# Splitting the attention masking between VectorE and GpSimd, inside the skewed chunk pipeline

A Trainium2 kernel in raw Bass, reviewed for correctness before it was run.

## The reference

~~~python
import numpy as np
import jax
import jax.numpy as jnp
def _softmax(x, axis=-1):
    return jax.nn.softmax(x, axis=axis)
def _gelu(x):
    return jax.nn.gelu(x, approximate=True)
def _silu(x):
    return jax.nn.silu(x)
def _sigmoid(x):
    return jax.nn.sigmoid(x)
def _layernorm(x, axis=-1, eps=1e-05):
    m = jnp.mean(x, axis=axis, keepdims=True)
    v = jnp.var(x, axis=axis, keepdims=True)
    return (x - m) / jnp.sqrt(v + eps)
def _scatter_add(tgt, idx, src, axis=0):
    return tgt.at[idx].add(src)
def _segment_sum(src, seg, n):
    return jax.ops.segment_sum(src, seg, n)
kernel_name = 'mk_sandwich_d1_jaxref_r4_b61a87'
def setup_inputs(seed: int=0):
    np.random.seed(seed)
    _w = jnp.asarray
    def _L0_attn_setup():
        import jax, jax.numpy as jnp
        import numpy as np
        N_IN = 256
        KSIZE = 31
        PAD_L = 30
        HEADS = 16
        key = jax.random.key(seed)
        k1, k2 = jax.random.split(key)
        B, T, C = (2, 512, N_IN)
        x = jax.random.normal(k1, (B, T, C), dtype=jnp.float32)
        w_lin = jax.random.normal(k2, (HEADS * KSIZE, C), dtype=jnp.float32) * (1.0 / np.sqrt(C))
        return {'x': x, 'w_lin': w_lin}
    _L0_attn_in = _L0_attn_setup()
    def _L0_ffn_setup():
        import jax, jax.numpy as jnp
        import numpy as np
        HIDDEN = 256
        MOE_FF = 128
        SHARED_FF = 704
        NUM_EXPERTS = 16
        TOP_K = 2
        NORM_TOPK = True
        key = jax.random.key(seed)
        ks = jax.random.split(key, 8)
        s = 0.02
        return {'layer_input': jax.random.normal(ks[0], (1, 512, HIDDEN), dtype=jnp.float32), 'gate_w': jax.random.normal(ks[1], (NUM_EXPERTS, HIDDEN), dtype=jnp.float32) * s, 'w_gate_up': jax.random.normal(ks[2], (NUM_EXPERTS, HIDDEN, 2 * MOE_FF), dtype=jnp.float32) * s, 'w_down': jax.random.normal(ks[3], (NUM_EXPERTS, MOE_FF, HIDDEN), dtype=jnp.float32) * s, 'shared_w_gate': jax.random.normal(ks[4], (SHARED_FF, HIDDEN), dtype=jnp.float32) * s, 'shared_w_up': jax.random.normal(ks[5], (SHARED_FF, HIDDEN), dtype=jnp.float32) * s, 'shared_w_down': jax.random.normal(ks[6], (HIDDEN, SHARED_FF), dtype=jnp.float32) * s, 'shared_gate_w': jax.random.normal(ks[7], (1, HIDDEN), dtype=jnp.float32) * s}
    _L0_ffn_in = _L0_ffn_setup()
    _d = {'L0_attn_x': _L0_attn_in['x'], 'L0_attn_w_lin': _L0_attn_in['w_lin'], 'L0_ffn_gate_w': _L0_ffn_in['gate_w'], 'L0_ffn_w_gate_up': _L0_ffn_in['w_gate_up'], 'L0_ffn_w_down': _L0_ffn_in['w_down'], 'L0_ffn_shared_w_gate': _L0_ffn_in['shared_w_gate'], 'L0_ffn_shared_w_up': _L0_ffn_in['shared_w_up'], 'L0_ffn_shared_w_down': _L0_ffn_in['shared_w_down'], 'L0_ffn_shared_gate_w': _L0_ffn_in['shared_gate_w']}
    _x0 = _d['L0_attn_x']
    _d['L0_attn_x'] = jax.random.normal(jax.random.fold_in(jax.random.key(seed), 1), (4, 2048, 256), dtype=_x0.dtype)
    del _x0
    return _d
def reference(L0_attn_x, L0_attn_w_lin, L0_ffn_gate_w, L0_ffn_w_gate_up, L0_ffn_w_down, L0_ffn_shared_w_gate, L0_ffn_shared_w_up, L0_ffn_shared_w_down, L0_ffn_shared_gate_w):
    def _L0_attn_ref(x, w_lin):
        import jax, jax.numpy as jnp
        import numpy as np
        N_IN = 256
        KSIZE = 31
        PAD_L = 30
        HEADS = 16
        B, T, C = x.shape
        H, K, P = (HEADS, KSIZE, PAD_L)
        R = C // H
        w = jnp.einsum('btc,fc->btf', x, w_lin).reshape(B, T, H, K)
        w = jax.nn.softmax(w.astype(jnp.float32), axis=-1).astype(x.dtype)
        w = w.transpose(0, 2, 1, 3)
        t_idx = jnp.arange(T)[:, None]
        s_idx = jnp.arange(T)[None, :]
        kidx = s_idx - t_idx + P
        mask = (kidx >= 0) & (kidx < K)
        kidx_c = jnp.clip(kidx, 0, K - 1)
        we = jnp.take_along_axis(w, jnp.broadcast_to(kidx_c, (B, H, T, T)), axis=-1)
        we = jnp.where(mask, we, jnp.zeros((), dtype=we.dtype))
        xh = x.reshape(B, T, H, R).transpose(0, 2, 1, 3)
        out = jnp.einsum('bhts,bhsr->bhtr', we, xh)
        return out.transpose(0, 2, 1, 3).reshape(B, T, C)
    def _L0_ffn_ref(layer_input, gate_w, w_gate_up, w_down, shared_w_gate, shared_w_up, shared_w_down, shared_gate_w):
        import jax, jax.numpy as jnp
        import numpy as np
        HIDDEN = 256
        MOE_FF = 128
        SHARED_FF = 704
        NUM_EXPERTS = 16
        TOP_K = 2
        NORM_TOPK = True
        B, S, D = layer_input.shape
        x = layer_input.reshape(-1, D)
        N = x.shape[0]
        shared = jax.nn.silu(x @ shared_w_gate.T) * (x @ shared_w_up.T) @ shared_w_down.T
        shared = shared * jax.nn.sigmoid(x @ shared_gate_w.T)
        logits = x @ gate_w.T
        probs = jax.nn.softmax(logits.astype(jnp.float32), axis=-1)
        rw, sel = jax.lax.top_k(probs, TOP_K)
        if NORM_TOPK:
            rw = rw / rw.sum(axis=-1, keepdims=True)
        rw = rw.astype(x.dtype)
        combine = jnp.zeros((N, NUM_EXPERTS), x.dtype).at[jnp.arange(N)[:, None], sel].set(rw)
        gu = jnp.einsum('nd,edf->nef', x, w_gate_up)
        g, h = jnp.split(gu, 2, axis=-1)
        h = jax.nn.silu(g) * h
        expert_out = jnp.einsum('nef,efd,ne->nd', h, w_down, combine)
        out = expert_out + shared
        return out.reshape(B, S, D)
    x = L0_attn_x
    x = x + _layernorm(_L0_attn_ref(_layernorm(x, axis=-1), L0_attn_w_lin), axis=-1)
    x = x + _layernorm(_L0_ffn_ref(_layernorm(x, axis=-1), L0_ffn_gate_w, L0_ffn_w_gate_up, L0_ffn_w_down, L0_ffn_shared_w_gate, L0_ffn_shared_w_up, L0_ffn_shared_w_down, L0_ffn_shared_gate_w), axis=-1)
    return x
_drawn_inputs = setup_inputs
def setup_inputs(seed=0):
    import zlib
    import numpy as np
    out = dict(_drawn_inputs(seed))
    spreads = {}
    factors = {}
    for name, (base, spread) in spreads.items():
        noise = np.random.default_rng([zlib.crc32(name.encode()), seed]).standard_normal(out[name].shape)
        drawn = base * np.exp(spread * noise) if base else spread * noise
        out[name] = jnp.asarray(drawn.astype(out[name].dtype))
    for name, factor in factors.items():
        out[name] = (out[name] * factor).astype(out[name].dtype)
    return out
~~~

## The kernel before

This version read memory that it had not written, or went out of bounds:

~~~text
RuntimeError: Attempt to read data for sbuf tensor mv2 (id: 42) accessed memory that's partially uninitialized
~~~

Parts that the change does not touch are left out, as marked.

~~~python
from contextlib import ExitStack
import concourse.bass as bass
from concourse import mybir
F32 = mybir.dt.float32
F32R = mybir.dt.float32r
U32 = mybir.dt.uint32
I32 = mybir.dt.int32
ALU = mybir.AluOpType
ACT = mybir.ActivationFunctionType
AX = mybir.AxisListType
P = 128
BATCH, SEQ, C = 4, 2048, 256
T = BATCH * SEQ
HEADS, KS, HC = 16, 31, 16
CC = C // P
J = 32
HALVES = 2
NB = T // J // HALVES
NBB = SEQ // J
HS, NG = 4, 4
SLOT_C = C // HS
MW = SLOT_C + HS
CB = 8
NCH = NB // CB
NT = T // P
FF, E, MF = 704, 16, 128
FT = 6
FL = FF - (FT - 1) * P
GW = 18
TOPK = 2
NBLK = T * TOPK // P + E - 1
SLOTS = (NBLK + 1) * P
SPARE = NBLK + 1 + E
PACK, PACK_BITS = 5, 4
EPS = 1e-5
CONSTS = 8 + 4 * HS
# ... lines 37 to 39 left out
def build_program(nc, x, wd, gw, wsh, wdn, we, out):
    first_d = nc.dram_tensor("first_stores", [32, P, 4], F32).ap()
    xn_d = nc.dram_tensor("xn_scratch", [BATCH, NBB + 1, J, C], F32).ap()
    yn_d = nc.dram_tensor("yn_scratch", [NT, P, C], F32).ap()
    ynt_d = nc.dram_tensor("ynt_scratch", [NT, P, CC, P], F32).ap()
    x2_d = nc.dram_tensor("x2_scratch", [NT, P, C], F32).ap()
    sh_d = nc.dram_tensor("shared_scratch", [NT // 2, P, C], F32).ap()
    xg_d = nc.dram_tensor("sorted_rows", [(SPARE + E) * P, C], F32).ap()
    yg_d = nc.dram_tensor("expert_rows", [SLOTS, C], F32).ap()
    with ExitStack() as ctx:
        def sb(name, shape, dt=F32):
            return ctx.enter_context(nc.sbuf_tensor(name, shape, dt))
# ... lines 52 to 61 left out
        pb = [ctx.enter_context(nc.psum_tensor(f"bank{i}", [P, 512], F32)) for i in range(8)]
        top = TopTwo(nc, logits, sb, ctx.enter_context(nc.semaphore("top_step")))
        attention(nc, x, wd, gw, first_d, xn_d, yn_d, ynt_d, x2_d, ident, ones, neg_half, eps, logits, top, pb)
        sems = {n: ctx.enter_context(nc.semaphore("sh_" + n)) for n in Shared.SEMS}
        yt = sb("yt", [P, 2, 4, CC, P])
        cleared = ctx.enter_context(nc.semaphore("cleared"))
# ... lines 68 to 71 left out
        with ExitStack() as inner:
            eh = inner.enter_context(nc.sbuf_tensor("eh", [P, E, 3 * C], F32R))
            el = inner.enter_context(nc.sbuf_tensor("el", [P, E, 3 * C], F32R))
# ... lines 75 to 77 left out
class TopTwo:
    EARLY = NT - 8
# ... lines 80 to 90 left out
    def over_experts(t, n):
        return t[:, :, None].to_broadcast([P, n, E])
    def find(self, ve, lo, hi, pick, rest):
        v, n = self.nc.vector, hi - lo
        lg = self.logits[:, lo:hi, 0:E]
        rv = self.rev[:, None, :].to_broadcast([P, n, E])
        for k in range(TOPK):
            src = lg if k == 0 else rest[:]
            best, which = self.best[:, k, lo:hi], self.which[:, k, lo:hi]
            self.done(ve, v.tensor_reduce(best, src, AX.X, ALU.max))
            self.done(ve, v.tensor_tensor(pick[:], src, self.over_experts(best, n), ALU.is_equal))
            self.done(ve, v.tensor_tensor(pick[:], pick[:], rv, ALU.mult))
            self.done(ve, v.tensor_reduce(which, pick[:], AX.X, ALU.max))
            if k == 0:
                self.done(ve, v.tensor_tensor(pick[:], rv, self.over_experts(which, n), ALU.is_equal))
                self.done(ve, v.scalar_tensor_tensor(rest[:], pick[:], -3e38, lg, ALU.mult, ALU.add))
def skewed(eng, count, *work):
    lead, lag = max(0, *(o for o, _ in work)), max(0, *(-o for o, _ in work))
# ... lines 109 to 112 left out
    U = 4 if count - lead - lag >= 8 else 2
# ... lines 114 to 121 left out
def attention(nc, x, wd, gw, first_d, xn_d, yn_d, ynt_d, x2_d, ident, ones, neg_half, eps, logits, top, pb):
    x_blk = x.rearrange("(h u) (b j) c -> h (u b) j c", h=HALVES, j=J)
    x_nat = x.rearrange("a (n p) c -> (a n) p c", p=P)
    with ExitStack() as ctx:
        def sb(name, shape, dt=F32):
            return ctx.enter_context(nc.sbuf_tensor(name, shape, dt))
        def sem(name):
            return ctx.enter_context(nc.semaphore(name))
# ... lines 130 to 140 left out
        mx = sb("mx", [P, 2, 2, HEADS])
        ew = sb("ew", [P, 2, 2, NG, HS, J])
        probs = sb("probs", [P, NB, NG, J])
        xbd = sb("xbd", [P, 2, CB + 1, MW, NG])
        am = sb("am", [P, 2, NG, CB, 2, J])
        mask = sb("mask", [P, 2, J])
        ot = sb("ot", [P, 2, NG, CB * J])
        xr = sb("xr", [P, 2, 2, C])
        rs = sb("rs", [P, 2, HEADS])
        av = sb("av", [P, 2, 2, C])
        st2 = sb("st2", [P, 2, 2, 6])
        mv2 = sb("mv2", [P, 2, 4, 2])
        rstd2 = sb("rstd2", [P, 2, 4])
        shift2 = sb("shift2", [P, 2, 4])
        x2 = sb("x2", [P, 2, 2, C])
        st3 = sb("st3", [P, 2, 2, 6])
        yn = sb("yn", [P, 2, 2, C])
        ynt = sb("ynt", [P, 2, 2, CC, P])
        gws = sb("gws", [P, CC, GW])
        pick = sb("a_pick", [P, top.EARLY, E])
        rest = sb("a_rest", [P, top.EARLY, E])
        zero = sb("zero", [P, C])
        names = """ve_passed sp_passed w_in w_hi w_lo zeros consts gw_in padded
            x_in0 x_in1 st_ok mv_ok var_ok dev_ok norm_ok xn_ok xn_out0 xn_out1
            psx_full xth_ok xtl_ok psl_full mx_ok sub_ok exp_ok pse_full probs_ok
            xs_in0 xs_in1 am_ok pso_full ot_ok psb_full rs_ok av_ok st2_ok mv2_ok var2_ok dev2_ok norm2_ok
            z_ok xr_in0 xr_in1 x2_ok st3_ok mv3_ok yn_ok psy_full ynt_ok psg_full lg_ok
            x2_out0 x2_out1 yn_out0 yn_out1 ynt_out0 ynt_out1""".split()
        s = {n: sem(n) for n in names}
        block = ctx.enter_context(nc.Block())
        psx, psl, pse = pb[0:2], (pb[2:4], pb[4:6]), pb[6:8]
        pso, psb, psy = (pb[0:2], pb[2:4]), pb[4:6], pb[6:8]
        NPR = J // 2
        xn_rows = xn_d.rearrange("a b j c -> (a b) j c")
        @block.sync
        def _(sp):
            sp.dma_start(wraw[:], wd).then_inc(s["w_in"], 16)
            sp.dma_start(gws[:], gw).then_inc(s["gw_in"], 16)
            sp.wait_ge(s["consts"], CONSTS)
            with sp.Fori(0, HALVES) as h:
                def load_x(i, q):
                    sp.wait_ge(s["xn_ok"], (h * NPR + i) * 2 + 2)
                    sp.dma_start(xt[:, q], x_blk[h, :, bass.ds(i * 2, 2), :]).then_inc(s[f"x_in{q}"], 16)
                def store_xn(i, q):
                    sp.wait_ge(s["xn_ok"], (h * NPR + i) * 2 + 6)
                    for u in range(2):
                        sp.dma_start(xn_d[h * 2 + u, 1:, bass.ds(i * 2, 2), :],
                                     xn[64 * u:64 * u + 64, q]).then_inc(s[f"xn_out{q}"], 16)
                skewed(sp, NPR, (4, load_x), (2, store_xn))
                sp.wait_ge(s["zeros"], 1)
                for u in range(2):
# ... lines 192 to 195 left out
                def load_xs(i, q):
                    n = h * NCH + i
                    sp.wait_ge(s["pso_full"], n + 1)
                    start = h * (2 * (NBB + 1)) + i * CB + i // (NCH // 2)
                    for k in range(HS):
                        sp.dma_start(xbd[32 * k:32 * k + 32, q, :, HC * k:HC * k + HC, :].rearrange("p b r g -> p b (r g)"),
                                     xn_rows[bass.ds(start, CB + 1), :, k * SLOT_C:(k + 1) * SLOT_C].rearrange("b j c -> j b c")
                                     ).then_inc(s[f"xs_in{q}"], 16)
                def load_xr(i, q):
# ... lines 205 to 215 left out
                def store_ynt(i, q):
                    n = h * NCH + i
                    sp.wait_ge(s["ynt_ok"], n * 2 + 2)
                    sp.dma_start(ynt_d[bass.ds(n * 2, 2)].rearrange("n p c t -> p n c t"), ynt[:, q]).then_inc(s[f"ynt_out{q}"], 16)
                skewed(sp, NCH, (2, load_xs), (0, load_xr), (-2, store_x2), (-4, store_yn), (-5, store_ynt))
            for q in range(2):
                for name in ("x2_out", "yn_out", "ynt_out"):
                    sp.wait_ge(s[f"{name}{q}"], HALVES * NCH * 8 + 16)
        @block.gpsimd
        def _(po):
# ... lines 226 to 230 left out
            nc.gpsimd.memset(xbd[:], 0.0).then_inc(s["consts"], 1)
            nc.gpsimd.memset(mask[:], 1.0).then_inc(s["consts"], 1)
            nc.gpsimd.iota(top.iota[:], pattern=[[-1, E]], base=E, channel_multiplier=0).then_inc(s["consts"], 1)
            po.wait_ge(s["zeros"], 1)
# ... lines 235 to 238 left out
            for k in range(HS):
                part = slice(32 * k, 32 * k + 32)
                po.wait_ge(s["consts"], done)
                nc.gpsimd.memset(xbd[part, :, :, SLOT_C + k:SLOT_C + k + 1, :], 1.0).then_inc(s["consts"], 1)
                nc.gpsimd.affine_select(out=mask[part, 0], in_=mask[part, 0], compare_op=ALU.is_ge, fill=0.0, base=-2,
                                        pattern=[[-1, J]], channel_multiplier=1).then_inc(s["consts"], 1)
                nc.gpsimd.affine_select(out=mask[part, 1], in_=mask[part, 1], compare_op=ALU.is_ge, fill=0.0, base=0,
                                        pattern=[[1, J]], channel_multiplier=-1).then_inc(s["consts"], 1)
                done += 3
                po.wait_ge(s["consts"], done)
                nc.gpsimd.affine_select(out=mask[part, 1], in_=mask[part, 1], compare_op=ALU.is_ge, fill=0.0, base=J - 2,
                                        pattern=[[-1, J]], channel_multiplier=1).then_inc(s["consts"], 1)
                done += 1
            po.wait_ge(s["consts"], CONSTS)
            def scales(n, q, mv_, rstd_, shift_, k, lo, hi):
# ... lines 254 to 257 left out
                nc.gpsimd.tensor_tensor(rstd_[:, q, lo:hi], rstd_[:, q, lo:hi], neg_half[:, 0:w], ALU.pow).then_inc(s[f"dev{k}_ok"], 1)
                po.wait_ge(s[f"dev{k}_ok"], n + 1)
                nc.gpsimd.tensor_tensor(shift_[:, q, lo:hi], shift_[:, q, lo:hi], rstd_[:, q, lo:hi], ALU.mult).then_inc(s[f"norm{k}_ok"], 1)
            po.sem_inc(s["x2_ok"], 4)
            with po.Fori(0, HALVES) as h:
                def residual(i, q):
                    n = h * NCH + i
                    po.wait_ge(s[f"xr_in{q}"], (n - q) * 8 + 16)
                    po.wait_ge(s[f"x2_out{q}"], (n - q) * 8 + 16)
                    po.wait_ge(s["yn_ok"], n * 2 + 2)
                    for t in range(2):
                        po.wait_ge(s["z_ok"], n * 2 + t + 1)
                        nc.gpsimd.tensor_tensor(x2[:, q, t], av[:, q, t], xr[:, q, t], ALU.add).then_inc(s["x2_ok"], 1)
                def scales1(i, q):
                    n = h * NPR + i
                    po.wait_ge(s["mv_ok"], n * 2 + 2)
                    scales(n, q, mv, rstd, shift, "", 0, 2)
                def scales23(i, q):
                    fresh, old = not isinstance(i, int) or i < NCH, not isinstance(i, int) or i >= 2
                    if fresh:
                        po.wait_ge(s["mv2_ok"], (h * NCH + i) * 2 + 2)
                    if old:
                        po.wait_ge(s["mv3_ok"], (h * NCH + i - 2) * 2 + 2)
                    scales(h * (NCH + 2) + i, q, mv2, rstd2, shift2, 2, 0 if fresh else 2, 4 if old else 2)
                skewed(po, NPR, (3, scales1))
                skewed(po, NCH, (-2, residual), (-1, scales23))
                for i in range(2):
                    scales23(NCH + i, i)
        @block.vector
        def _(ve):
            for name, places in (("xtl_ok", 2), ("sub_ok", 4), ("av_ok", 2)):
                ve.sem_inc(s[name], places)
            ve.wait_ge(s["w_hi"], 1)
            nc.vector.tensor_tensor(wl[:], wraw[:], wh[:].bitcast(F32), ALU.subtract).then_inc(s["w_lo"], 1)
            with ve.Fori(0, HALVES) as h:
                def spread(i, q):
                    for u in range(2):
                        m = (h * NPR + i) * 2 + u
                        ve.wait_ge(s["psl_full"], m + 5)
                        nc.vector.tensor_reduce(mx[:, q, u], psl[q][u][:].rearrange("p (h r) -> p h r", r=J), AX.X, ALU.max
                                                ).then_inc(s["mx_ok"], 1)
                    for u in range(2):
                        m = (h * NPR + i) * 2 + u
                        ve.wait_ge(s["mx_ok"], m + 1)
                        ve.wait_ge(s["pse_full"], m + 1)
                        nc.vector.tensor_tensor(
                            ew[:, q, u].rearrange("p g k r -> p k g r"),
                            psl[q][u][:].rearrange("p (k g r) -> p k g r", k=HS, g=NG),
                            mx[:, q, u].rearrange("p (k g) -> p k g", k=HS)[:, :, :, None].to_broadcast([P, HS, NG, J]),
                            ALU.subtract).then_inc(s["sub_ok"], 1)
                def low(i, q):
                    for u in range(2):
                        ve.wait_ge(s["xth_ok"], (h * NPR + i) * 2 + u + 1)
                        nc.vector.tensor_tensor(xtl[:, q, u], psx[u][:, 0:C], xth[:, q, u].bitcast(F32),
                                                ALU.subtract).then_inc(s["xtl_ok"], 1)
                def moments(i, q):
                    n = h * NPR + i
                    ve.wait_ge(s[f"x_in{q}"], (n - q) * 8 + 16)
                    for u in range(2):
                        nc.vector.bn_stats(st[:, q, u], xt[:, q, u]).then_inc(s["st_ok"], 1)
                    for u in range(2):
                        wait_apart(ve, s["ve_passed"], s["st_ok"], n * 2 + u + 1)
                        nc.vector.bn_aggr(mv[:, q, u], st[:, q, u]).then_inc(s["mv_ok"], 1)
                skewed(ve, NPR, (-1, spread), (1, low), (3, moments))
                def masked(i, q):
                    n = h * NCH + i
                    ve.wait_ge(s["probs_ok"], (h + 1) * J)
                    ve.wait_ge(s["pso_full"], n + 1)
                    for g in range(NG):
                        nc.vector.tensor_tensor(
                            am[:, q, g],
                            probs[:, bass.ds(i * CB, CB), g, None, :].to_broadcast([P, CB, 2, J]),
                            mask[:, None].to_broadcast([P, CB, 2, J]), ALU.mult).then_inc(s["am_ok"], 1)
                def divided(i, q):
                    for t in range(2):
                        m = (h * NCH + i) * 2 + t
                        pv = psb[t][:, 0:NG * MW].rearrange("p (g w) -> p g w", g=NG)
                        ve.wait_ge(s["psb_full"], m + 1)
                        nc.vector.reciprocal(rs[:, t].rearrange("p (k g) -> p g k", g=NG),
                                             pv[:, :, SLOT_C:MW]).then_inc(s["rs_ok"], 1)
                        ve.wait_ge(s["rs_ok"], m + 1)
                        nc.vector.tensor_tensor(
                            av[:, q, t].rearrange("p (k g r) -> p g k r", k=HS, g=NG),
                            pv[:, :, 0:SLOT_C].rearrange("p g (k r) -> p g k r", k=HS),
                            rs[:, t].rearrange("p (k g) -> p g k", g=NG)[:, :, :, None].to_broadcast([P, NG, HS, HC]),
                            ALU.mult).then_inc(s["av_ok"], 1)
                    for t in range(2):
                        m = (h * NCH + i) * 2 + t
                        ve.wait_ge(s["av_ok"], m + 3)
                        nc.vector.bn_stats(st2[:, q, t], av[:, q, t]).then_inc(s["st2_ok"], 1)
                    for t in range(2):
                        m = (h * NCH + i) * 2 + t
                        wait_apart(ve, s["ve_passed"], s["st2_ok"], m + 1)
                        nc.vector.bn_aggr(mv2[:, q, t], st2[:, q, t]).then_inc(s["mv2_ok"], 1)
                def moments3(i, q):
                    n = h * NCH + i
                    ve.wait_ge(s["norm2_ok"], h * (NCH + 2) + i + 1)
                    for t in range(2):
                        ve.wait_ge(s["x2_ok"], n * 2 + t + 5)
                        nc.vector.bn_stats(st3[:, q, t], x2[:, q, t]).then_inc(s["st3_ok"], 1)
                    for t in range(2):
                        wait_apart(ve, s["ve_passed"], s["st3_ok"], n * 2 + t + 1)
                        nc.vector.bn_aggr(mv2[:, q, 2 + t], st3[:, q, t]).then_inc(s["mv3_ok"], 1)
                skewed(ve, NCH, (1, masked), (-1, divided), (-2, moments3))
            ve.wait_ge(s["consts"], CONSTS)
            top.done(ve, nc.vector.tensor_copy(top.rev[:], top.iota[:]))
# ... lines 364 to 366 left out
        def _(act):
# ... lines 368 to 375 left out
            with act.Fori(0, HALVES) as h:
                def normal(i, q):
# ... lines 378 to 380 left out
                    for u in range(2):
                        nc.scalar.activation(xn[:, q, u].rearrange("p (k r g) -> p k g r", k=HS, g=NG),
                                             xt[:, q, u].rearrange("p (k g r) -> p k g r", k=HS, g=NG), ACT.Identity, scale=rstd[:, q, u:u + 1],
                                             bias=shift[:, q, u:u + 1]).then_inc(s["xn_ok"], 1)
                def high(i, q):
# ... lines 386 to 394 left out
                def keep(i, q):
                    for u in range(2):
                        act.wait_ge(s["pse_full"], (h * NPR + i) * 2 + u + 5)
                        nc.scalar.activation(probs[:, :, :, bass.ds(i * 2 + u, 1)].rearrange("p b g j -> p g b j"),
                                             pse[u][:].rearrange("p (g b j) -> p g b j", g=NG, j=1),
                                             ACT.Copy).then_inc(s["probs_ok"], 1)
                skewed(act, NPR, (-2, keep), (1, high), (-1, exps), (2, normal))
                def put_logits(i, q):
                    for t in range(2):
                        m = (h * NCH + i) * 2 + t
                        act.wait_ge(s["psg_full"], m + 1)
                        nc.scalar.activation(logits[:, bass.ds(m, 1), :], psy[t][:, None, C:C + GW], ACT.Copy).then_inc(s["lg_ok"], 1)
                def centred(i, q):
                    act.wait_ge(s["norm2_ok"], h * (NCH + 2) + i + 1)
                    for t in range(2):
                        nc.scalar.activation(av[:, q, t], av[:, q, t], ACT.Identity, scale=rstd2[:, q, t:t + 1],
                                             bias=shift2[:, q, t:t + 1]).then_inc(s["z_ok"], 1)
                def normal2(i, q):
                    n = h * NCH + i
                    act.wait_ge(s["norm2_ok"], h * (NCH + 2) + i + 3)
                    act.wait_ge(s[f"yn_out{q}"], (n - q) * 8 + 16)
                    for t in range(2):
# ... lines 417 to 425 left out
                def take(i, q):
                    n = h * NCH + i
                    for k in range(2):
                        act.wait_ge(s["pso_full"], n + 3)
                        nc.scalar.activation(ot[0:MW, q, 2 * k:2 * k + 2, :],
                                             pso[q][k][0:MW, :].rearrange("p (g t) -> p g t", g=2), ACT.Copy
                                             ).then_inc(s["ot_ok"], 1)
                skewed(act, NCH, (-6, put_logits), (-2, centred), (-4, normal2), (-5, turned), (0, take))
        @block.tensor
        def _(pe):
            pe.wait_ge(s["consts"], CONSTS)
            pe.wait_ge(s["w_lo"], 1)
            pe.wait_ge(s["gw_in"], 16)
            for name, places in (("psl_full", 4), ("pse_full", 4), ("pso_full", 2)):
                pe.sem_inc(s[name], places)
            with pe.Fori(0, HALVES) as h:
# ... lines 442 to 449 left out
                def taps(i, q):
                    for u in range(2):
                        m = (h * NPR + i) * 2 + u
                        pe.wait_ge(s["xtl_ok"], m + 3)
                        pe.wait_ge(s["sub_ok"], m + 1)
                        k = 0
                        for c in range(CC):
                            for a, w in ((xth, wh), (xth, wl), (xtl, wh)):
                                ins = nc.tensor.matmul(psl[q][u][:], a[:, q, u, c * P:(c + 1) * P],
                                                       w[:, c, :, bass.ds(31 - (i * 2 + u), J)],
                                                       start=(k == 0), stop=(k == 5))
                                k += 1
                        ins.then_inc(s["psl_full"], 1)
                def turn_e(i, q):
                    for u in range(2):
                        pe.wait_ge(s["exp_ok"], (h * NPR + i) * 2 + u + 1)
                        for g in range(NG):
                            ins = nc.tensor.transpose(pse[u][:, g * P:(g + 1) * P],
                                                      ew[:, q, u, g].rearrange("p k r -> p (k r)"), ident[:])
                        ins.then_inc(s["pse_full"], 1)
                skewed(pe, NPR, (-2, turn_e), (1, turn_x), (0, taps))
                def products(i, q, k):
                    n = h * NCH + i
                    pe.wait_ge(s[f"xs_in{q}"], (n - q) * (8 * HS) + 16 * HS)
                    pe.wait_ge(s["am_ok"], (n + 1) * NG)
                    for g in (2 * k, 2 * k + 1):
                        o = pso[q][k][0:MW, (g % 2) * CB * J:(g % 2 + 1) * CB * J]
                        mov = am[:, q, g].rearrange("p b s j -> p (b s j)")
                        for b in range(-1, CB):
                            lo, hi = max(b, 0) * J, min(b + 2, CB) * J
                            m0 = 64 * b + 32 if b >= 0 else 0
                            ins = nc.tensor.matmul(o[:, lo:hi], xbd[:, q, b + 1, :, g], mov[:, m0:m0 + hi - lo],
                                                   start=(g % 2 == 0 and b < 0), stop=(g % 2 == 1 and b == CB - 1),
                                                   skip_group_check=True)
                    if k == 1:
                        ins.then_inc(s["pso_full"], 1)
                def turn_out(i, q):
                    n = h * NCH + i
                    pe.wait_ge(s["ot_ok"], n * 2 + 2)
                    for t in range(2):
                        pe.wait_ge(s["av_ok"], n * 2 + t + 1)
                        for g in range(NG):
                            ins = nc.tensor.transpose(psb[t][:, g * MW:(g + 1) * MW], ot[0:MW, q, g, t * P:(t + 1) * P],
                                                      ident[0:MW, 0:MW])
                        ins.then_inc(s["psb_full"], 1)
                def turn_yn(i, q):
                    for t in range(2):
                        m = (h * NCH + i) * 2 + t
                        pe.wait_ge(s["yn_ok"], m + 5)
# ... lines 499 to 502 left out
                def router(i, q):
                    for t in range(2):
# ... lines 505 to 508 left out
                        ins.then_inc(s["psg_full"], 1)
                skewed(pe, NCH, (0, lambda i, q: products(i, q, 0)), (-1, turn_out), (-5, turn_yn),
                       (0, lambda i, q: products(i, q, 1)), (-5, router))
def routing(nc, logits, slots, share, shgate, block_expert, no_row, xg_d, cleared, sems, yt, ynt_d, ident, ones, wsh, wdn, split, top, pb):
    with ExitStack() as ctx:
        def sb(name, shape, dt=F32):
            return ctx.enter_context(nc.sbuf_tensor(name, shape, dt))
        def sem(name):
            return ctx.enter_context(nc.semaphore(name))
        NBK = NBLK + 1
# ... lines 519 to 525 left out
        NBT = -(-NBK // P)
# ... lines 527 to 560 left out
        def clear(eng, which):
            eng.wait_ge(s_clear, 2)
            rows = xg_d.rearrange("(b p) c -> b p c", p=P)
            for e in which:
                b = eng.value_load(clear_i[0:1, e:e + 1], min_val=0, max_val=SPARE + E - 1 if e < E else SPARE - E)
                n = 1 if e < E else E
                eng.dma_start(rows[bass.ds(b, n)].rearrange("b p c -> p b c"), no_row[:, None, :].to_broadcast([P, n, C])
                              ).then_inc(cleared, 16)
        @block.sync
# ... lines 570 to 614 left out
        def _(ve):
# ... lines 616 to 622 left out
            for k in range(TOPK):
                done(v.tensor_tensor(hot[:, k], rev[:, None, :].to_broadcast([P, NT, E]),
                                     top.over_experts(top.which[:, k], NT), ALU.is_equal))
            v.tensor_tensor(both[:], hot[:, 0], hot[:, 1], ALU.add).then_inc(s_hot, 1)
            v.tensor_tensor(gap[:], best[:, 1], best[:, 0], ALU.subtract).then_inc(s_gap, 1)
            ve.wait_ge(s_exp, 2)
            done(v.tensor_scalar(den[:], gap[:], 1.0, None, ALU.add))
            done(v.reciprocal(share[:, :, 0], den[:]))
            done(v.tensor_tensor(share[:, :, 1], gap[:], share[:, :, 0], ALU.mult))
            done(v.tensor_scalar(zs[:], zs[:], 1.0, None, ALU.add))
            done(v.reciprocal(shgate[:], zs[:]))
            ve.wait_ge(s_sums, 4)
# ... lines 635 to 639 left out
            done(v.tensor_tensor_scan(upto[:].rearrange("p e t -> p (e t)"), ones_l[:].rearrange("p e t -> p (e t)"),
                                      cs[:].rearrange("p e t -> p (e t)"), 0.0, ALU.mult, ALU.add))
            done(v.memset(edge[:, 0:1], 0.0))
            done(v.tensor_copy(edge[:, 1:E + 1], upto[:, :, NT - 1]))
            done(v.tensor_tensor(cnt[:], edge[:, 1:E + 1], edge[:, 0:E], ALU.subtract))
            done(v.tensor_scalar(nblk[:], cnt[:], 1.0 / P, (P - 1.0) / (2 * P), ALU.mult, ALU.add))
            done(v.tensor_scalar(nblk[:], nblk[:], 8388608.0, 8388608.0, ALU.add, ALU.subtract))
            done(v.tensor_tensor_scan(cblk[:], ones_l[:, 0, 0:E], nblk[:], 0.0, ALU.mult, ALU.add))
            done(v.tensor_tensor(base[:], cblk[:], nblk[:], ALU.subtract))
            done(v.scalar_tensor_tensor(base[:], base[:], float(P), edge[:, 0:E], ALU.mult, ALU.subtract))
            done(v.tensor_scalar(clear_f[:, 0:E], rev[0:1], -1.0, float(SPARE + E), ALU.mult, ALU.add))
            done(v.tensor_scalar(has[:], nblk[0:1], 1.0, None, ALU.min))
            done(v.tensor_tensor(last[:], cblk[0:1], clear_f[:, 0:E], ALU.subtract))
            done(v.scalar_tensor_tensor(last[:], last[:], -1.0, has[:], ALU.add, ALU.mult))
            done(v.tensor_tensor(clear_f[:, 0:E], clear_f[:, 0:E], last[:], ALU.add))
            done(v.tensor_copy(clear_f[:, E:E + 1], cblk[0:1, E - 1:E]))
            v.tensor_copy(clear_i[:], clear_f[:]).then_inc(s_clear, 1)
            done(v.tensor_tensor(upto[:], upto[:], cs[:], ALU.subtract))
            done(v.tensor_tensor(upto[:], upto[:], base[:, :, None].to_broadcast([P, E, NT]), ALU.add))
            for k in range(2):
                done(v.tensor_tensor(pos[:, half * k:half * k + half], pb[k][:].rearrange("p (t e) -> p t e", e=E),
                                     upto[:, :, half * k:half * k + half].rearrange("p e t -> p t e"), ALU.add))
            for k in range(TOPK):
                done(v.tensor_tensor(at[:, k], hot[:, k], pos[:], ALU.mult))
                done(v.tensor_reduce(slot_f[:, k], at[:, k], AX.X, ALU.add))
                done(v.tensor_copy(slots[:, :, k], slot_f[:, k]))
            done(v.tensor_tensor(passed[:], cblk[:, None, :].to_broadcast([P, NBT, E]),
                                 blk[:, :, None].to_broadcast([P, NBT, E]), ALU.is_le))
            done(v.tensor_reduce(bcol[:], passed[:], AX.X, ALU.add))
            v.tensor_scalar(bcol[:], bcol[:], float(E - 1), None, ALU.min).then_inc(s_turn, 1)
            ve.wait_ge(s_turn, 2)
            done(v.tensor_copy(bexp[:, 0:NBK], pb[4][0:1, 0:NBK]))
            src = bexp
            for k in range(1, PACK):
                done(v.scalar_tensor_tensor(packed[:], bexp[:, k:k + NBK + PACK], float(1 << (PACK_BITS * k)),
                                            src[:, 0:NBK + PACK], ALU.mult, ALU.add))
                src = packed
            done(v.tensor_copy(block_expert[:], packed[:]))
SHARED_CHUNKS = T // 512 // 2
# ... lines 679 to 682 left out
class Shared:
    SEMS = "yt_in0 yt_in1 yh_ok yl_ok gu_full sg_ok hf_ok hh_ok hl_ok dn_full so_ok".split()
    def __init__(self, ctx, nc, name, sems, base, split, yt, ynt_d, shgate, so, pb):
        def sb(n, shape, dt=F32):
            return ctx.enter_context(nc.sbuf_tensor(name + n, shape, dt))
# ... lines 688 to 720 left out
    def leave(self, act, i, q):
        n = self.base + i
        act.wait_ge(self.s["dn_full"], n + 1)
        for t in range(4):
            self.nc.scalar.activation(self.so[:, t:t + 1], self.pb[4 + 2 * q + t // 2][:, None, (t % 2) * C:(t % 2 + 1) * C], ACT.Copy,
                                      scale=self.shgate[:, bass.ds(n * 4 + t, 1)]).then_inc(self.s["so_ok"], 1)
    def credits(self, ve):
# ... lines 728 to 734 left out
    def gated(self, ve, i, q, m):
        f, k = self.size(m), m % 2
        ve.wait_ge(self.s["sg_ok"], (self.base + i) * FT + m + 1)
        up = self.pb[2 * k + 1][:] if m < FT - 1 else self.pb[2 * k][FL:2 * FL, :]
        self.nc.vector.tensor_tensor(self.hf[0:f, k], self.sg[0:f, k], up, ALU.mult).then_inc(self.s["hf_ok"], 1)
    def hidden_low(self, ve, i, q, m):
        f, k, g = self.size(m), m % 2, (m + FT * q) % 4
# ... lines 742 to 781 left out
def shared_and_scatter(nc, sems, we, split, eh, el, yt, ynt_d, yn_d, xg_d, first_d, slots, shgate, sh_d, cleared, pb):
    with ExitStack() as ctx:
        EPC = E // SHARED_CHUNKS
        TPC = NT // SHARED_CHUNKS
        eraw = ctx.enter_context(nc.sbuf_tensor("eraw", [P, EPC, 3 * C], F32))
        yr = ctx.enter_context(nc.sbuf_tensor("yr", [P, TPC // 2, 2, C], F32))
        sl = ctx.enter_context(nc.sbuf_tensor("sl", [P, 2, TPC // 2, 2, TOPK], U32))
        names = "passed e_in0 e_in1 e_hi e_lo yr_in0 yr_in1 yr_in2 yr_in3 sl_ok sc_out0 sc_out1 sc_out2 sc_out3 so_out".split()
        s = {n: ctx.enter_context(nc.semaphore("s_" + n)) for n in names}
        so = ctx.enter_context(nc.sbuf_tensor("sso", [P, 4, C], F32))
# ... lines 792 to 815 left out
        def _(po):
            po.wait_ge(cleared, 16 * (E + 1))
            with po.Fori(0, SHARED_CHUNKS // 2) as h:
                for q in range(2):
                    i = h * 2 + q
                    for t in range(TPC // 2):
                        po.wait_ge(s["sl_ok"], i * (TPC // 2) + t + 1)
                        wait_apart(po, s["passed"], s[f"yr_in{t}"], i * 16 + 16)
                        for u in range(2):
                            for k in range(TOPK):
                                nc.gpsimd.indirect_dma_start(
                                    out=xg_d, out_offset=bass.IndirectOffsetOnAxis(ap=sl[:, q, t, u, k:k + 1], axis=0),
                                    in_=yr[:, t, u], in_offset=None).then_inc(s[f"sc_out{t}"], 16)
            for t in range(TPC // 2):
                po.wait_ge(s[f"sc_out{t}"], SHARED_CHUNKS * 64)
# ... lines 831 to 881 left out
def experts(nc, sems, eh, el, yt, ynt_d, first_d, xg_d, yg_d, ident, ones, block_expert, pb):
    NBK = NBLK + 1
    with ExitStack() as ctx:
        def sb(name, shape, dt=F32):
            return ctx.enter_context(nc.sbuf_tensor(name, shape, dt))
        def sem(name):
            return ctx.enter_context(nc.semaphore(name))
        R = 8
# ... lines 890 to 903 left out
        AHEAD = R - 2
        FROM = 1
        TO = FROM + (NBK - AHEAD - FROM) // R * R
        def steps(eng, step, enter=None):
            for n in range(-2, FROM):
                step(n, n % R)
# ... lines 910 to 1001 left out
        def _(ve):
# ... lines 1003 to 1007 left out
            def gated(b, r):
                ve.wait_ge(s["sg_ok"], b + 1)
                nc.vector.tensor_tensor(hm[:, r % 2], sg[:, r % 2], pg[r % 2][:, MF:2 * MF], ALU.mult).then_inc(s["hm_ok"], 1)
            def h_low(b, r):
                ve.wait_ge(s["hh_ok"], b + 1)
# ... lines 1013 to 1018 left out
def shared_and_combine(nc, sems, split, yt, first_d, ynt_d, x2_d, yg_d, sh_d, ones, neg_half, eps, slots, share, shgate, out, pb):
    out_t = out.rearrange("a (n p) c -> (a n) p c", p=P)
    G = 4
    with ExitStack() as ctx:
        def sb(name, shape, dt=F32):
            return ctx.enter_context(nc.sbuf_tensor(name, shape, dt))
# ... lines 1025 to 1038 left out
        s = {n: ctx.enter_context(nc.semaphore("c_" + n)) for n in names}
# ... lines 1040 to 1069 left out
        def _(po):
# ... lines 1071 to 1079 left out
            def scales(v, i):
# ... lines 1081 to 1087 left out
                po.wait_ge(s[f"dev_ok{v}"], i * 2 + 2)
                nc.gpsimd.tensor_tensor(shift[:, v], shift[:, v], rstd[:, v], ALU.mult).then_inc(s[f"norm_ok{v}"], 1)
            gather(0, 0)
            gather(1, 0)
# ... lines 1092 to 1125 left out
        def _(ve):
# ... lines 1127 to 1130 left out
            def sums(v, i, tiles):
# ... lines 1132 to 1137 left out
                for k, m, c in each():
# ... lines 1139 to 1141 left out
                    nc.vector.scalar_tensor_tensor(ff[:, v, k:k + 1], y[:, v, k, 0:1], share[:, bass.ds(m, 1), 0],
                                                   (so if v else kept)[:, k:k + 1], ALU.mult, ALU.add).then_inc(s[f"s1_ok{v}"], 1)
                for k, m, c in each():
                    ve.wait_ge(s[f"s1_ok{v}"], c + 1)
                    nc.vector.scalar_tensor_tensor(ff[:, v, k], y[:, v, k, 1], share[:, bass.ds(m, 1), 1], ff[:, v, k],
                                                   ALU.mult, ALU.add).then_inc(s[f"s2_ok{v}"], 1)
                for k, m, c in each():
                    ve.wait_ge(s[f"s2_ok{v}"], c + 1)
# ... lines 1150 to 1216 left out
def kernel(**inputs):
# ... lines 1218 to 1222 left out
    args = [nc.dram_tensor(n, a.shape, mybir.dt.from_np(a.dtype), kind="ExternalInput").ap() for n, a in arrays.items()]
    out = nc.dram_tensor("out", (BATCH, SEQ, C), F32, kind="ExternalOutput").ap()
# ... lines 1225 to 1228 left out
~~~

## The change

In the attention stage, VectorE multiplied the softmax taps by the band mask for all four head groups of each chunk. The change gives the last group to GpSimd as `masked_last`, with its own semaphore `am3_ok`, and leaves three groups on VectorE. TensorE waits for the VectorE groups before either half of the products, and for `am3_ok` only before the second half, which reads group 3. The aim is to shorten VectorE's share of each chunk while GpSimd works beside it.

~~~diff
--- before.py
+++ after.py
@@ -162,9 +162,9 @@
         zero = sb("zero", [P, C])
         names = """ve_passed sp_passed w_in w_hi w_lo zeros consts gw_in padded
             x_in0 x_in1 st_ok mv_ok var_ok dev_ok norm_ok xn_ok xn_out0 xn_out1
             psx_full xth_ok xtl_ok psl_full mx_ok sub_ok exp_ok pse_full probs_ok
-            xs_in0 xs_in1 am_ok pso_full ot_ok psb_full rs_ok av_ok st2_ok mv2_ok var2_ok dev2_ok norm2_ok
+            xs_in0 xs_in1 am_ok am3_ok pso_full ot_ok psb_full rs_ok av_ok st2_ok mv2_ok var2_ok dev2_ok norm2_ok
             z_ok xr_in0 xr_in1 x2_ok st3_ok mv3_ok yn_ok psy_full ynt_ok psg_full lg_ok
             x2_out0 x2_out1 yn_out0 yn_out1 ynt_out0 ynt_out1""".split()
         s = {n: sem(n) for n in names}
         block = ctx.enter_context(nc.Block())
@@ -278,10 +278,18 @@
                         po.wait_ge(s["mv2_ok"], (h * NCH + i) * 2 + 2)
                     if old:
                         po.wait_ge(s["mv3_ok"], (h * NCH + i - 2) * 2 + 2)
                     scales(h * (NCH + 2) + i, q, mv2, rstd2, shift2, 2, 0 if fresh else 2, 4 if old else 2)
+                def masked_last(i, q):
+                    n = h * NCH + i
+                    po.wait_ge(s["probs_ok"], (h + 1) * J)
+                    po.wait_ge(s["pso_full"], n + 1)
+                    nc.gpsimd.tensor_tensor(
+                        am[:, q, NG - 1],
+                        probs[:, bass.ds(i * CB, CB), NG - 1, None, :].to_broadcast([P, CB, 2, J]),
+                        mask[:, None].to_broadcast([P, CB, 2, J]), ALU.mult).then_inc(s["am3_ok"], 1)
                 skewed(po, NPR, (3, scales1))
-                skewed(po, NCH, (-2, residual), (-1, scales23))
+                skewed(po, NCH, (1, masked_last), (-2, residual), (-1, scales23))
                 for i in range(2):
                     scales23(NCH + i, i)
         @block.vector
         def _(ve):
@@ -322,9 +330,9 @@
                 def masked(i, q):
                     n = h * NCH + i
                     ve.wait_ge(s["probs_ok"], (h + 1) * J)
                     ve.wait_ge(s["pso_full"], n + 1)
-                    for g in range(NG):
+                    for g in range(NG - 1):
                         nc.vector.tensor_tensor(
                             am[:, q, g],
                             probs[:, bass.ds(i * CB, CB), g, None, :].to_broadcast([P, CB, 2, J]),
                             mask[:, None].to_broadcast([P, CB, 2, J]), ALU.mult).then_inc(s["am_ok"], 1)
@@ -470,9 +478,11 @@
                 skewed(pe, NPR, (-2, turn_e), (1, turn_x), (0, taps))
                 def products(i, q, k):
                     n = h * NCH + i
                     pe.wait_ge(s[f"xs_in{q}"], (n - q) * (8 * HS) + 16 * HS)
-                    pe.wait_ge(s["am_ok"], (n + 1) * NG)
+                    pe.wait_ge(s["am_ok"], (n + 1) * (NG - 1))
+                    if k == 1:
+                        pe.wait_ge(s["am3_ok"], n + 1)
                     for g in (2 * k, 2 * k + 1):
                         o = pso[q][k][0:MW, (g % 2) * CB * J:(g % 2 + 1) * CB * J]
                         mov = am[:, q, g].rearrange("p b s j -> p (b s j)")
                         for b in range(-1, CB):
~~~

## The check

The check is the build for the chip, then a run in the instruction-level simulator with its race detector on. The run must end, and the outputs must be finite and agree with the reference within bounds. The ways it can end:

A. it passes
B. a data race: two accesses to the same memory (SBUF, PSUM or DRAM) that nothing orders, a PSUM bank conflict among them
C. a semaphore race: a wait that different increments can meet, or an increment or clear that is not ordered with a wait and can change what the wait sees
D. deadlock or hang: instructions wait on each other for ever, whether the build finds the cycle, the simulator stops, or the run times out
E. NaN or inf turns up in an output or on the way
F. wrong values: finite, but they differ from the reference by more than the check allows
G. a read of memory that was never written or still holds another tile's data, or an access out of bounds
H. the build refuses the kernel: no space, an operand or instruction that the hardware rules do not allow, or a check of the builder such as low-precision accumulation
I. the chip stops the program with an error

## The review, before the run

**Least trusted: `scales23` and `mv2`.** The version before stopped on a partially uninitialised read of `mv2`, and no changed line touches that buffer. VectorE writes `mv2[:, q, 0:2]` in `divided` and `mv2[:, q, 2:4]` in `moments3`. GpSimd reads them in `scales23`, which picks its range with `old = not isinstance(i, int) or i >= 2`.

A loop-register `i` therefore always means columns 0:4. That is right only if the rolled part of `skewed` never hands `scales23` an index below 2.

The call has offsets -2 and -1, so lag is 2. The natural first rolled step is n = lag = 2, which is the first step where every offset is in range. There `scales23` gets i = n - 1 = 1 as an expression.

At h = 0 its wait on `mv3_ok` is (0 + 1 - 2)*2 + 2 = 0, which holds at once. It then reads `mv2[:, 1, 0:4]`. Columns 0:2 come from `divided(1)`. Columns 2:4 of slot 1 are first written by `moments3(1)`, which itself waits for this `scales23` through `norm2_ok`. Half written and half not is exactly the earlier message.

The new item has offset +1, so lead goes from 0 to 1. The steady steps go from 14 to 13, and U stays 4, with 12 rolled steps in either case. Lead adds a peeled step at n = -1 and moves the upper limit. It does not move the first rolled step if that is lag.

The body of `skewed` is partly left out. If it rounds its start using lead, the rolled part could begin at n = 3. Then i = 2 and the read is good by accident. Putting the remainder in front would have started the old version at 4, where it could not have failed this way, so that layout is unlikely.

**`am[:, q, 3]`.** GpSimd writes the full [P, CB, 2, J]; TensorE reads it in `products(…, 1)` after `pe.wait_ge(s["am3_ok"], n + 1)`. There is one increment per chunk, 16 per half, and n = h*16 + i, so the counts match. Reuse of the slot waits on `pso_full >= n + 1`; with two credits that means products of n - 2 are finished. Safe.

**`am_ok`.** Three increments per chunk against `(n + 1) * (NG - 1)`. The k = 0 half reads only groups 0 and 1. Safe.

**`probs`.** `probs_ok >= (h + 1) * J` covers 16*2 writes per half. The overwrite in the second half goes through `pse_full`, after TensorE has passed the last `am3_ok` wait. Safe.

**`mask`.** GpSimd has already passed `po.wait_ge(s["consts"], CONSTS)`. Each Pool core reads only its own partitions. Safe.

**Deadlock.** At GpSimd step n, `masked_last(n+1)` waits for `products(n-1)` before running `residual(n-2)` and `scales23(n-1)`. Products n - 1 need `turn_out(n-2)` and `turn_yn(n-6)`. The latter needs `normal2(n-6)`, hence `scales23(n-4)`, from GpSimd step n - 3. `divided(n-3)` needs `moments3(n-5)`, hence `residual(n-5)`, also step n - 3. Everything needed lies in earlier steps, so there is no cycle. The first `masked_last(0)` of a half comes after all of `scales1`, so the first phase can finish.

**`av` and `x2`.** VectorE's order still puts `moments3(i-2)`, which waits for `residual(i-2)`, before `divided(i)` overwrites `av`. Unchanged.

**Legality.** All operands are float32 in SBUF, with three free dimensions as on VectorE. GpSimd touches no PSUM here. The attention list becomes 59 semaphores; the Trainium skill's overview gives 256 per core. A register-held offset on a GpSimd operand is a new form.

**Numerics.** It is the same float32 product on another engine, with a mask of 0 and 1, so no difference is expected.

The new handshake holds up. The inherited hazard in `scales23` is still open, and only an accidental shift of the rolled start would close it.

A 0.14, B 0.02, C 0.01, D 0.03, E 0.01, F 0.01, G 0.76, H 0.02, I 0.00.

Forecast: G.

## The result

The version read memory that it had not written, or went out of bounds.

~~~text
RuntimeError: Attempt to read data for sbuf tensor mv2 (id: 42) accessed memory that's partially uninitialized
~~~

## The repair

A later version passed the same check. Against the failing version:

~~~diff
--- before.py
+++ after.py
@@ -262,18 +262,20 @@
             with po.Fori(0, HALVES) as h:
                 def residual(i, q):
                     n = h * NCH + i
                     po.wait_ge(s[f"xr_in{q}"], (n - q) * 8 + 16)
                     po.wait_ge(s[f"x2_out{q}"], (n - q) * 8 + 16)
                     po.wait_ge(s["yn_ok"], n * 2 + 2)
                     for t in range(2):
                         po.wait_ge(s["z_ok"], n * 2 + t + 1)
                         nc.gpsimd.tensor_tensor(x2[:, q, t], av[:, q, t], xr[:, q, t], ALU.add).then_inc(s["x2_ok"], 1)
+                def nothing(i, q):
+                    pass
                 def scales1(i, q):
                     n = h * NPR + i
                     po.wait_ge(s["mv_ok"], n * 2 + 2)
                     scales(n, q, mv, rstd, shift, "", 0, 2)
                 def scales23(i, q):
                     fresh, old = not isinstance(i, int) or i < NCH, not isinstance(i, int) or i >= 2
                     if fresh:
                         po.wait_ge(s["mv2_ok"], (h * NCH + i) * 2 + 2)
                     if old:
@@ -282,19 +284,19 @@
                 def masked_last(i, q):
                     n = h * NCH + i
                     po.wait_ge(s["probs_ok"], (h + 1) * J)
                     po.wait_ge(s["pso_full"], n + 1)
                     nc.gpsimd.tensor_tensor(
                         am[:, q, NG - 1],
                         probs[:, bass.ds(i * CB, CB), NG - 1, None, :].to_broadcast([P, CB, 2, J]),
                         mask[:, None].to_broadcast([P, CB, 2, J]), ALU.mult).then_inc(s["am3_ok"], 1)
                 skewed(po, NPR, (3, scales1))
-                skewed(po, NCH, (1, masked_last), (-2, residual), (-1, scales23))
+                skewed(po, NCH, (1, masked_last), (-2, residual), (-1, scales23), (-3, nothing))
                 for i in range(2):
                     scales23(NCH + i, i)
         @block.vector
         def _(ve):
             for name, places in (("xtl_ok", 2), ("sub_ok", 4), ("av_ok", 2)):
                 ve.sem_inc(s[name], places)
             ve.wait_ge(s["w_hi"], 1)
             nc.vector.tensor_tensor(wl[:], wraw[:], wh[:].bitcast(F32), ALU.subtract).then_inc(s["w_lo"], 1)
             with ve.Fori(0, HALVES) as h:
~~~

## Which parts matter

Each of these was run through the same check:

- only the part of the repair at lines 271 to 271 (from `def scales1(i, q):`) of the failing version: read memory that it had not written, or went out of bounds, as before

## Why

**The fault.** `scales23` decides which columns it touches with `fresh, old = not isinstance(i, int) or i < NCH, not isinstance(i, int) or i >= 2`. In a peeled step `i` is a Python int and the test `i >= 2` works. In the rolled part `i` is an expression, so `old` is true whatever value it takes, and the range becomes 0:4.

The call `skewed(po, NCH, (1, masked_last), (-2, residual), (-1, scales23))` gives a lag of 2. Step 2 is the first in which every item is in range on the low side. If the rolled part starts there, its first `scales23` has i = 2 - 1 = 1.

In the first half (h = 0) that call meets these waits:
- `mv2_ok`: (0 + 1)*2 + 2 = 4, met once `divided(0)` and `divided(1)` have written `mv2[:, q, 0:2]` of both slots.
- `mv3_ok`: (0 + 1 - 2)*2 + 2 = 0, met at once.

It then works on `mv2[:, 1, 0:4]`. Columns 2:4 of slot 1 are first written by `moments3(1)`. That waits for `norm2_ok` at 1 + 1 = 2, which is reached only when this same `scales23(1)` ends. The columns therefore cannot have been written yet. Two columns written and two not is the "partially uninitialized" read of `mv2`.

**Not the cause.** The version before the change stopped with the same message. Moving group 3 to `masked_last` touches neither `mv2` nor its semaphores. Its +1 offset raises the lead only, and the lead did not move the start of the rolled part past step 2.

**The repair.** The entry `(-3, nothing)` raises the lag from 2 to 3, so step 2 is peeled. There i = 1 is an int, `old` is false, and only columns 0:2 are read. The first rolled step is then 3, with i = 2. Its wait on `mv3_ok` is (2 - 2)*2 + 2 = 2, which means `moments3(0)` has filled columns 2:4 of slot 0. Each later trip waits for its own `moments3` in the same way.

The function `nothing` does no work; only its offset counts. The run with only `def nothing` added failed as before, so the changed `skewed` call is what matters. That call cannot stand without the definition.

This is a cure for the read: the unwritten columns are no longer read at all, and nothing was filled just to quiet the check. It leaves the assumption in `scales23` in place: the function still relies on never being handed an expression below 2.

**Not settled.** The body of `skewed` is partly left out, so the rolled start at the lag is inferred from the two failures and the pass. The lag of 3 also makes 12 steady steps instead of 13, a whole number of trips at U = 4. No run separates that from the shift of the start. The reads of `mv2` inside `scales` are also left out. Peeling by an explicit minimum lag in `skewed` would serve the same end (not run).

## On a chip

Probably only the checker objects: from the visible lines, the first half's stray results go to columns 2:4 of `rstd2` and `shift2` in slot 1, and `normal2(1)` waits for `norm2_ok` at 4, by which time `scales23(3)` has rewritten them from valid moments. In the second half the same early call reads the finished moments of the half before, so it reads no unwritten bytes. This rests on the code alone, with part of `scales` and the body of `normal2` left out, and no chip run is shown.

## The review in hindsight

The review was right, and for the right reason. The deciding step was reading `not isinstance(i, int)` as "always means columns 0:4" and then asking for the smallest value an expression can hold: "There `scales23` gets i = n - 1 = 1 as an expression." The `mv3_ok` wait worked out to 0, and `moments3(1)` was placed behind this very call through `norm2_ok`, which closed the case.

It also asked whether the new +1 offset could move the rolled start by accident. It used the earlier failure to argue against a remainder peeled in front, since that layout would have started the old version at step 4. The repair fits the diagnosis: on that reading it moves the start deliberately through the lag, though no run separates this from the changed number of steady steps. No real flaw shows in the result.

## What to carry to other kernels

When a helper chooses its range by testing whether an index is a Python int, work out the smallest and largest index the rolled loop can hand it, and check the guard at those values. A `wait_ge` whose threshold comes out at zero on the first trip orders nothing. When the version before stopped with an error, check whether the change touches the lines behind that error; here it altered the same pipeline call but not the lag, and the same message came back.
